# A change to a kernel

A Trainium2 kernel in raw Bass. Each change is traced through the code before it is run; then its result is given, and at the end why.

## The kernel

This version passes the check below. Parts that the changes do not touch are left out, as marked.

~~~python
from contextlib import ExitStack
import concourse.bass as bass
from concourse import mybir
F32 = mybir.dt.float32
F32R = mybir.dt.float32r
F16 = mybir.dt.float16
U32 = mybir.dt.uint32
I32 = mybir.dt.int32
BF16 = mybir.dt.bfloat16
ALU = mybir.AluOpType
ACT = mybir.ActivationFunctionType
AX = mybir.AxisListType.X
P = 128
BATCH, SEQ, C = 4, 512, 128
TOK = BATCH * SEQ
TILES = TOK // P
QT = SEQ // P
BLOCKS = TOK // 512
EPS = 1e-5
G, E = 8, 8
GTOK = TOK // G
CAP = (int(2.0 * GTOK / E) + 3) // 4 * 4
HID0 = 688
HCH = -(-HID0 // P)
HP = 8 * -(-HID0 // (8 * HCH))
HSZ = [min(HP, HID0 - HP * c) for c in range(HCH)]
SLOTS = E * CAP
# ... lines 28 to 35 left out
ICH = HID1 // P
# ... lines 37 to 46 left out
TILE_ORDER = [n // 2 + STATIC * (n % 2) for n in range(STATIC + SPARE)]
# ... lines 48 to 54 left out
POOL_UNITS = BLOCKS
OH_CHUNK = 8
# ... lines 57 to 74 left out
EARLY = 4 * SLOTS // HID1
SPLIT_ORDER = [("up", e) for e in range(EARLY)] + [("router", 0), ("up", E)] + [("up", e) for e in range(EARLY, E)] + \
              [("down", E)] + [("down", e) for e in range(E)]
FIRST_DOWN = SPLIT_ORDER.index(("down", E))
SPLITS = len(SPLIT_ORDER)
# ... lines 80 to 88 left out
def constants():
    import numpy as np
    t = np.zeros((P, CONST_N), np.float32)
    def part(name):
# ... lines 93 to 104 left out
    part("e_slots")[:] = SLOTS1 * np.arange(E)
    part("spare_slots")[:] = SLOTS1 * (STATIC - 1 - np.arange(E))
    part("e_id")[:] = np.arange(E)
    part("spare_id")[:] = np.arange(SPARE)
    part("rev")[:] = E - np.arange(E)
    lane = np.arange(P) % 32
    part("q_lo")[:, 0] = np.where(lane // HD == 1, -1.0, 0.0)
    part("k_lo")[:, 0] = np.where(lane // HD == 2, -1.0, np.where((lane == MROW) | (lane == MROW + 1), 1.0, 0.0))
    part("k_one")[:, 0] = np.where((lane == MROW) | (lane == MROW + 1), 1.0, 0.0)
# ... lines 114 to 131 left out
def program(nc, a, const, out):
    ctx = ExitStack()
    with ctx:
# ... lines 135 to 138 left out
        def over(name, under, skip, shape, dt):
            return nc.alloc_sbuf_tensor_at(name, shape, dt, offset=where[under] + skip)
        def sem(name):
            return ctx.enter_context(nc.semaphore(name))
        def sems(phase, names):
            return {n: sem(f"{phase}_{n}") for n in names.split()}
        K = sb("consts", [P, CONST_N])
        def const_part(name, rows=P):
            lo, hi = CONST_AT[name]
            return K[0:rows, lo:hi]
# ... lines 149 to 157 left out
        X = sb("X", [P, TILES, C])
        normed = sb("normed", [P, 2 * TOK])
        XN = normed[:, 0:TOK].rearrange("p (t c) -> p t c", t=TILES)
        XT = normed[:, TOK:2 * TOK]
        XTH = over("xt_high", "normed", 4 * TOK, [P, TOK], F32R)
# ... lines 163 to 171 left out
        lg, ex, raw, eq, key, m1, rest, m2, place = [te("r_" + n) for n in
                                                   "lg ex raw eq key m1 rest m2 place".split()]
        m1_b, m1c_b, m2_b = te("r_m1b", BF16), te("r_m1cb", BF16), te("r_m2b", BF16)
        top, sm, rs, km, gate1, gate2, some2 = [tt("t_" + n) for n in
                                                                   "top sm rs km gate1 gate2 some2".split()]
        w1t, w2t, e2t, dent = [tt("t_" + n) for n in "w1 w2 e2 den".split()]
        rw = sb("rw", [P, E])
        warena = sb("warena", [P, max(2 * (2 * HID0 + HCH * C), E1 * HID1)])
        aarena = sb("aarena", [P, max(10 * SEQ, E1 * HID1)], F32R)
        at = [(2 * HID0 + HCH * C) * n for n in range(2)]
# ... lines 182 to 188 stand in the diff
        ei = sb("ei", [P, E, G, CAP])
        eo = sb("eo", [P, G, E, CAP])
        ei_h = over("ei_high", "ei", 0, [P, E, G, CAP], F32R)
        w_l = [over(f"w_low{n}", "warena", 4 * o, [P, 2, HID0], F32R) for n, o in enumerate(at)]
        wo_l = [over(f"wo_low{n}", "warena", 4 * (o + 2 * HID0), [P, HCH, C], F32R) for n, o in enumerate(at)]
        hid0_f = normed[:, 0:RING0 * 512].rearrange("p (c s) -> p c s", c=RING0)
        hid0_l = over("hid0_low", "normed", 0, [P, RING0, 512], F32R)
        hid0_h = over("hid0_high", "normed", 4 * RING0 * 512, [P, RING0, 512], F32R)
# ... lines 197 to 203 left out
        u1 = sb("u1", [P, E1, HID1])
        d1 = sb("d1", [P, E1, ICH, C])
        u1l = over("u1_low", "u1", 0, [P, E1, HID1], F32R)
        d1l = over("d1_low", "d1", 0, [P, E1, ICH, C], F32R)
        ei_l = over("ei_low", "d1", 0, [P, E, G, CAP], F32R)
        u1h = over("u1_high", "aarena", 0, [P, E1, HID1], F32R)
        d1h = over("d1_high", "warena", 0, [P, E1, ICH, C], F32R)
        eo_f = eo[:, :, :, :].rearrange("p g e c -> p (g e c)")
        h1 = eo_f[0:RH + 1, 0:TOK]
        wide_f = wide[:, :, :].rearrange("p t s -> p (t s)")
        def wide_part(k, n):
            return wide_f[:, 1024 * k:1024 * k + n]
        hid_h = over("hid_high", "wide", 0, [P, RING, 512], F32R)
        hid_f = over("hid_full", "wide", 4 * RING * 512, [P, RING, 512], F32)
        hid_l = over("hid_low", "wide", 4 * RING * 512, [P, RING, 512], F32R)
        ei_f = ei[:, :, :, :].rearrange("p e g c -> p (e g c)")
        shared_t = cmb[:, :, :]
        yk = over("y_rows", "cmb", 0, [P, 4, 4, C], F32)
        oh_b = over("slot_in", "ei", 0, [P, PAIRS1, P], F16)
        oh_a = over("slot_block", "ei", 8192, [P, PAIRS1, TABLE], F16)
        y_t = over("y_turned", "ei", 0, [P, 2, 4, C], F32)
        x_t = over("x_rows", "ei", 12288, [P, 3, 4, C], F32)
        xh = over("x_high", "ei", 18432, [P, 2, 512], F32R)
        xl = over("x_low", "ei", 22528, [P, 2, 512], F32R)
        y_s = over("y_cols", "ei", 26624, [P, 2, 512], F32)
        spare_at = [("normed", 0), ("normed", 4 * TOK), ("cmb", 0)]
        spare_uh = [over(f"spare_uh{n}", u, o, [P, HID1], F32R) for n, (u, o) in enumerate(spare_at)]
        spare_ul = [over(f"spare_ul{n}", u, o + 2048, [P, HID1], F32R) for n, (u, o) in enumerate(spare_at)]
        spare_dh = [over(f"spare_dh{n}", u, o + 4096, [P, ICH, C], F32R) for n, (u, o) in enumerate(spare_at)]
        spare_dl = [over(f"spare_dl{n}", u, o + 6144, [P, ICH, C], F32R) for n, (u, o) in enumerate(spare_at)]
# ... lines 234 to 245 left out
        xn_d = nc.dram_tensor("xn_d", (TOK, C), F32).ap()
        y_d = nc.dram_tensor("y_d", ((STATIC + SPARE) * SLOTS1, C), F32).ap()
        awk, at = {}, 0
        for n, rows, cols in (("dq", KVL, C), ("uq", C, KVL), ("dkv", KVL, C), ("uk", C, KVL), ("uv", C, KVL),
                              ("o", C, C), ("q1", C, C), ("k1", C, C), ("v1", C, C), ("o1", C, C),
                              ("uqT", KVL, C), ("woT0", C, C), ("mqT", C, C), ("keffT", KVL, C), ("veff", KVL, C),
                              ("be1_rows", E1 * ICH, P), ("be2_rows", E1, C)):
            awk[n] = eo_f[0:rows, at:at + cols]
# ... lines 254 to 258 left out
        wv = sb("wv", [C, C])
        wqkv = sb("wqkv", [P, 3 * C])
        woT1 = sb("woT1", [C, C])
        bo_r = sb("bo_r", [1, C])
# ... lines 263 to 267 left out
        vtok = XN
# ... lines 269 to 274 left out
        o_T = over("o_T", "nm", 0, [P, 4 * P], F32)
        o_rows = ei_f[:, TOK:2 * TOK].rearrange("p (t c) -> p t c", t=TILES)
        kvT_t = eo_f[:, 0:4 * 2 * C].rearrange("p (s k d h) -> p s k d h", s=4, k=2, d=HD)
# ... lines 278 to 281 left out
        heads_d = nc.dram_tensor("heads_d", (BATCH, NH, SEQ, HD), F32).ap()
        orec = sb("orec", [P, 16])
        otmp = sb("otmp", [P, 16, HD])
        prepared = [(uqT, KVL, C), (woT0, C, C), (wq_rep[:, :, 0:3, :], C, C), (mqT, C, C), (keffT, KVL, C), (veff, KVL, C),
                    (wk_rep[:, :, 0:3, :], C, C), (wv[:, :], C, C)] + \
                   [(wqkv[:, C * n:C * n + C], C, C) for n in range(3)] + \
                   [(woT1[:, :], C, C), (be1c[:, :, :].rearrange("p e c -> p (e c)"), P, E1 * ICH), (be2c[:, :], P, E1)]
# ... lines 289 to 294 stand in the diff
        logits1 = experts_of(B[4], 0, TILES)
        ranks = experts_of(B[4], TILES * E, TILES + 1)
        table = B[4][:, (2 * TILES + 1) * E:(2 * TILES + 1) * E + TABLE]
        slot = experts_of(B[4], (2 * TILES + 1) * E + TABLE, TILES)
        gates_p, key_p = [experts_of(B[5], n * TILES * E, TILES) for n in range(2)]
        m12_p = experts_of(B[5], 2 * TILES * E, PAIRS1)
        m1_p, m2_p = [experts_of(B[5], n * TILES * E, TILES) for n in (2, 3)]
        b_p, a_p = [B[5][:, n * PAIRS1:(n + 1) * PAIRS1] for n in range(2)]
        token_p = B[5][:, 2 * PAIRS1:2 * PAIRS1 + TILES]
        x_in, ident_in, const_in, aw_in, f0_in, f1_in, consts_up, zeros_up, x_out = [
            sem(n) for n in "x_in ident_in const_in aw_in f0_in f1_in consts_up zeros_up x_out".split()]
        vec_self, pool_self = sem("vec_self"), sem("pool_self")
# ... lines 307 to 313 stand in the diff
        AT = ("v_ps v va a_full a_hi a_free mx_ps mx nm_hi nm nm_dma st exp pv os heads")
        MX = "qkv_ps qkv prod made sc_ps sub ex pv_free pv o o_out rows ot_ps ot out_ps x"
        PH = [sems("f0a", F0), sems("at0", AT), sems("f0b", F0),
              sems("f1", F1), sems("at1", MX)]
        PH.append(dict(PH[3]))
        for half, s in enumerate(PH):
            s["half"] = half
            s["split"] = {3: 0, 5: 1}.get(half)
            s["pass"] = {0: 0, 2: 1}.get(half)
            s["pass1"] = {3: 0, 5: 1}.get(half)
        PER1 = dict(xn_out=64, ones_row=1, h1_ps=4, h1=4, logits=1, shifted=1, ex=1, m=1, ranked=1, oh=PAIRS1 // OH_CHUNK, table=1, idx=1,
                    spare=1, dlt=1, tanh=1, up=ICH * UNITS1, silu=ICH * UNITS1, hi=UNITS1 - POOL_UNITS, rest_s=ICH * POOL_UNITS,
                    rest=ICH * (UNITS1 - POOL_UNITS), down=UNITS1, sh=BLOCKS, xg0=320, xg1=320, xg2=320, xt=15, xh=15, xl=15,
# ... lines 327 to 333 left out
        def head_products(queries, slot, q0, q1):
            n = q1 - q0
            q4 = queries.rearrange("p (q d) -> p q d", q=n).unsqueeze(3).to_broadcast([P, n, HD, NH])
            k4 = kvT_t[:, slot, 0, :, :].unsqueeze(1).to_broadcast([P, n, HD, NH])
            return prod[:, slot % 2, :].rearrange("p (q d k) -> p q d k", q=NH, d=HD)[:, q0:q1, :, :], q4, k4
        def expert_weights(n):
# ... lines 340 to 342 left out
            if which == "up":
                return u1[:, e, :], u1h[:, e, :], u1l[:, e, :]
            return [w[:, e, :, :].rearrange("p c o -> p (c o)") for w in (d1, d1h, d1l)]
        def nm_dmas(eng, s, units):
            for u, j in units:
                eng.wait_ge(s["nm"], u + 1)
                for part in range(2):
                    eng.dma_start(qs[j][MROW + part:MROW + part + 97:32, :].bitcast(F32), nm[:, part, :].bitcast(F32))\
                       .then_inc(s["nm_dma"], 16)
        @block.sync
        def _(sp):
# ... lines 354 to 373 left out
            def load_up(n, e):
                for k, w in enumerate(("w0", "w1")):
                    sp.dma_start(w_f[n][:, k, :], a[f"L0_ffn_{w}_kernel"][bass.ds(e, 1), :, :].rearrange("e m h -> m (e h)"))\
                      .then_inc(mx0[f"w_in{n}"], 16)
            def load_out(n, e):
                wo = a["L0_ffn_wo_kernel"][bass.ds(e, 1), :, :].rearrange("e h m -> (e h) m")
# ... lines 380 to 397 left out
            def mixing(s):
                with sp.Fori(0, BATCH) as i:
                    for n in range(4):
                        sp.wait_ge(s["o"], 4 * i + n + 1)
                        sp.dma_start(heads_d[bass.ds(i, 1), :, P * n:P * n + P, :].rearrange("b h p d -> p (b h) d"),
                                     o_all[:, bass.ds(4 * i + n, 1), :].rearrange("p t (h d) -> p (t h) d", h=NH))\
                          .then_inc(s["o_out"], 16)
                    sp.wait_ge(s["o_out"], 64 * i + 64)
                    rows = heads_d[bass.ds(i, 1), :, :, :].rearrange("b h s d -> (b h s d)")
                    sp.dma_start(o_rows[:, bass.ds(4 * i, 4), :], rows.rearrange("(t p c) -> p t c", p=P, c=C))\
                      .then_inc(s["rows"], 16)
            def mixture1(s):
                for q in range(BLOCKS):
                    sp.wait_ge(ln["xn"], TILES * s["half"] + 4 * q + 4)
                    sp.dma_start(xn_d.rearrange("(t p) c -> p t c", p=P)[:, 4 * q:4 * q + 4, :], XN[:, 4 * q:4 * q + 4, :])\
                      .then_inc(s["xn_out"], 16)
                def spare_weights(i):
                    r = i % SPARE_RING
                    e = sp.value_load(spare_e[0:1, i:i + 1], min_val=0, max_val=E - 1)
                    for dst, src in ((spare_uh, u1h), (spare_ul, u1l)):
                        sp.dma_start(dst[r][:, :].bitcast(F32), src[:, bass.ds(e, 1), :].rearrange("p e h -> p (e h)").bitcast(F32))\
                          .then_inc(s[f"sw{r}"], 16)
                    for dst, src in ((spare_dh, d1h), (spare_dl, d1l)):
                        sp.dma_start(dst[r][:, :, :].rearrange("p c o -> p (c o)").bitcast(F32),
                                     src[:, bass.ds(e, 1), :, :].rearrange("p e c o -> p (e c o)").bitcast(F32))\
                          .then_inc(s[f"sw{r}"], 16)
                def y_rows(v):
                    sp.wait_ge(s["taken"], n1(s, "taken", BLOCKS + v + 1))
                    rows = slice(SLOTS1 * TILE_ORDER[v], SLOTS1 * (TILE_ORDER[v] + 1))
                    sp.dma_start(y_d[rows, :].rearrange("(s p) c -> p s c", p=P), y_t[:, v % 2, :, :])\
# ... lines 428 to 430 left out
                sp.wait_ge(ln["xt_ps"], BLOCKS * (s["half"] + 1))
# ... lines 432 to 442 left out
            experts(PH[0])
            sp.dma_start(u1[:, 0:E, :], a[f1 + "We1"].rearrange("e c i -> c e i")).then_inc(f1_in, 16)
            sp.dma_start(u1[:, E, :], a[f1 + "Ws1"]).then_inc(f1_in, 16)
            maxima(PH[1])
            sp.wait_ge(PH[0]["down"], E)
            experts(PH[2])
            sp.wait_ge(PH[2]["up"], HCH * E)
# ... lines 450 to 452 left out
            mixture1(PH[3])
            mixing(PH[4])
            mixture1(PH[5])
            for q in range(4):
                sp.wait_ge(PH[5]["x"], n1(PH[5], "x", q + 1))
                sp.dma_start(out.rearrange("b (t p) c -> p (b t) c", p=P)[:, 4 * q:4 * q + 4, :],
                             X[:, 4 * q:4 * q + 4, :]).then_inc(x_out, 16)
            sp.wait_ge(x_out, 64)
        @block.gpsimd
        def _(pool):
            ch = Chain(pool, pool_self)
            pool.memset(ones_b[:, :], 1.0)
            pool.memset(ones[:, :], 1.0)
# ... lines 466 to 472 stand in the diff
                def pair(i, last=False):
                    for n in range(2):
                        e = E * s["pass"] + 2 * i + n
                        for k, (rows, c) in enumerate(((HP, slice(0, HCH - 1)), (HSZ[-1], slice(HCH - 1, HCH)))):
# ... lines 477 to 482 stand in the diff
                                pool.wait_ge(mx0["wh"], SPLITS0 * (e + 1) + k + 1)
# ... lines 484 to 495 stand in the diff
                pair(E // 2 - 1, last=True)
            def values(s):
                def fill(b, j):
                    pool.tensor_copy(va[j][:, :, :, 0:HD],
                                     vtok[:, bass.ds(4 * b, 4), 4 * HD * j:4 * HD * (j + 1)]
                                     .rearrange("p t (r d) -> p t r d", r=4)).then_inc(s["va"], 1)
# ... lines 502 to 513 left out
            def mixing(s):
# ... lines 515 to 519 left out
                def weigh(u, j):
# ... lines 521 to 523 left out
                    p4 = pr_t[:, j, :, :].unsqueeze(2).to_broadcast([P, NH, HD, NH])
                    v4 = kvT_t[:, j, 1, :, :].unsqueeze(1).to_broadcast([P, NH, HD, NH])
# ... lines 526 to 536 left out
                with pool.Fori(1, BATCH - 1) as i:
                    for n in range(4):
                        step(4 * i + n, n)
                for n in range(4):
                    step(12 + n, n, last=(n == 3))
                weigh(15, 3)
            def bias_row(s):
# ... lines 544 to 552 stand in the diff
                bias_row(s)
                for k in range(POOL_UNITS * ICH):
                    pool.wait_ge(s["silu"], n1(s, "silu", k + 1))
                    pool.tensor_tensor(hid_l[:, k % RING, :], hid_f[:, k % RING, :],
                                       hid_h[:, k % RING, :].bitcast(F32), ALU.subtract).then_inc(s["rest_s"], 1)
                pool.wait_ge(s["idx"], n1(s, "idx", 1))
                pool.wait_ge(s["xn_out"], n1(s, "xn_out", 16 * BLOCKS))
                for v in range(STATIC + SPARE):
                    if v >= 3:
                        pool.wait_ge(s["xt"], n1(s, "xt", v - 2))
                    for k in range(4):
                        pool.indirect_dma_start(x_t[:, v % 3, k, :], None, xn_d[:, :],
                                                bass.IndirectOffsetOnAxis(ap=idx_u[:, 4 * TILE_ORDER[v] + k:4 * TILE_ORDER[v] + k + 1],
                                                                          axis=0))\
                            .then_inc(s[f"xg{v % 3}"], 16)
                pool.wait_ge(s["y_out0"], n1(s, "y_out0", 16 * -(-(STATIC + SPARE) // 2)))
                pool.wait_ge(s["y_out1"], n1(s, "y_out1", 16 * ((STATIC + SPARE) // 2)))
                for g in range(GROUPS1):
                    if g >= 4:
                        pool.wait_ge(s["got"], n1(s, "got", g - 3))
                    for n in range(4):
                        col = TILES * (n % 2) + 2 * g + n // 2
# ... lines 575 to 583 stand in the diff
            mixture1(PH[3])
            mixing(PH[4])
            mixture1(PH[5])
        @block.scalar
        def _(act):
            roots = 0
            def norm_std(t0, t1):
                nonlocal roots
                roots += 1
                act.wait_ge(ln["var"], roots)
                act.activation(std[:, t0:t1], std[:, t0:t1], ACT.Sqrt).then_inc(ln["std"], 1)
            def norm(s):
                for q in range(4):
                    act.wait_ge(ln["xt_ps"], BLOCKS * s["half"] + q + 1)
                    dst = XT if s["split"] is None else XTH
                    act.activation(dst[:, 512 * q:512 * q + 512], B[q % 2], ACT.Copy).then_inc(ln["xt"], 1)
            def high_weights(first, last):
                for n in range(first, last):
# ... lines 602 to 604 left out
                    act.activation(hi, full, ACT.Copy).then_inc(split_h, 1)
            def take(k):
                dst, rows, cols = prepared[k]
                act.wait_ge(prep_ps, k + 1)
                src = B[k % 2][0:rows, 0:cols]
                if k in repeated:
                    src = src.rearrange("p (h d) -> p h d", h=NH).unsqueeze(2).to_broadcast([P, NH, 3, HD])
# ... lines 612 to 617 stand in the diff
                if not first:
                    act.wait_ge(f1_in, 16 * F1_LOADS)
                    high_weights(0, EARLY)
                if first:
                    act.wait_ge(zeros_up, 1)
                act.wait_ge(mx0["w_in0"], 32 + 16 * E * s["pass"])
# ... lines 624 to 631 stand in the diff
                act.sem_inc(s["eo"], 2)
                def outputs(i, n):
                    act.wait_ge(s["down"], 2 * i + n + 1)
                    act.activation(eo[:, :, bass.ds(2 * i + n, 1), :].rearrange("p g e c -> p g (e c)"),
                                   B[DOWN0[n]].rearrange("p (g c) -> p g c", g=G), ACT.Copy).then_inc(s["eo"], 1)
                def high(c, i, n, first, last):
                    if c < 2:
                        rows, cc = ((HP, slice(0, HCH - 1)), (HSZ[-1], slice(HCH - 1, HCH)))[c]
                        if c == 0:
                            act.wait_ge(mx0[f"wo_in{n}"], 32 * (i + 1) + 16 * E * s["pass"])
                        act.activation(wo_h[0:rows, n, cc, :], wo_s[n][0:rows, cc, :], ACT.Copy).then_inc(mx0["oh"], 1)
                    elif c == 2 and not (first and n == 0):
                        outputs(i if n else i - 1, 1 - n)
                    elif c in SPLIT_AT and not (last and n == 1):
                        if c == min(SPLIT_AT):
                            act.wait_ge(mx0[f"w_in{1 - n}"], 32 * (i + n + 1) + 16 * E * s["pass"])
                        hc = SPLIT_AT[c]
                        act.activation(w_h[:, :, hc], w_f[1 - n][:, :, hc], ACT.Copy).then_inc(mx0["wh"], 1)
                def pair(i, first=False, last=False):
                    for n in range(2):
                        for c in range(HCH):
# ... lines 653 to 659 left out
                            act.activation(hid0_h[0:m, ring, :], hid0_f[0:m, ring, :], ACT.Copy).then_inc(mx0["hh"], 1)
# ... lines 661 to 665 left out
                for g in range(G):
                    act.wait_ge(s["eot_ps"], g + 1)
                    act.activation(ei[:, g, :, :].rearrange("p a b -> p (a b)"), B[g % 2], ACT.Copy)\
                       .then_inc(s["eot"], 1)
                    if not first:
                        high_weights(EARLY + 2 * g, min(EARLY + 2 * g + 2, SPLITS))
# ... lines 672 to 674 left out
            def mixture1(s):
# ... lines 676 to 698 left out
                def inputs(w):
# ... lines 700 to 702 left out
                    act.activation(xh[:, w % 2, :], B[4], ACT.Copy).then_inc(s["xh"], 1)
# ... lines 704 to 721 left out
            def attention(s):
# ... lines 723 to 733 left out
                def step(u, j, base, do):
                    n = base
                    for x in range(8):
# ... lines 737 to 744 left out
                        if x == 1 and "o" in do:
                            act.wait_ge(s["pv"], u)
                            act.activation(osb, B[7], ACT.Copy).then_inc(s["os"], 1)
# ... lines 748 to 766 left out
                act.activation(osb, B[7], ACT.Copy).then_inc(s["os"], 1)
                norm_std(TILES - QT, TILES)
            def mixing(s):
# ... lines 770 to 782 left out
                def turned(b):
                    act.wait_ge(s["ot_ps"], b + 1)
                    act.activation(o_T[:, :], B[6], ACT.Copy).then_inc(s["ot"], 1)
# ... lines 786 to 811 left out
            mixing(PH[4])
            mixture1(PH[5])
        @block.vector
        def _(dve):
            ch = Chain(dve, vec_self)
            def bc(col, n=E):
                return col.unsqueeze(2).to_broadcast([P, TILES, n])
            def bce(row):
                return row.unsqueeze(1).to_broadcast([P, TILES, E])
# ... lines 821 to 828 left out
            def norm_stats(t0, t1):
# ... lines 830 to 837 left out
                dve.tensor_scalar(std[:, t0:t1], mv[:, t0:t1, 1], EPS, None, ALU.add).then_inc(ln["var"], 1)
            def norm_apply(t0, t1, part):
                dve.wait_ge(ln["std"], part)
                ch.step(dve.reciprocal(rstd[:, t0:t1], std[:, t0:t1]))
                for t in range(t0, t1):
                    dve.tensor_scalar(XN[:, t, :], X[:, t, :], mv[:, t, 0:1], rstd[:, t:t + 1], ALU.subtract, ALU.mult)\
                       .then_inc(ln["xn"], 1)
            def norm(s):
                for q in range(BLOCKS):
                    dve.wait_ge(ln["xt"], BLOCKS * s["half"] + q + 1)
                    cols = slice(512 * q, 512 * q + 512)
                    dve.tensor_tensor(XTL[:, cols], B[q % 2], XTH[:, cols].bitcast(F32), ALU.subtract)\
                       .then_inc(ln["xl"], 1)
            def softmax(s, lps, ex, raw, ready=1):
                dve.wait_ge(s["logits"], ready)
                ch.step(dve.tensor_reduce(top[:, :], lps, AX, ALU.max))
                dve.tensor_tensor(lg[:, :, :], lps, bc(top[:, :]), ALU.subtract).then_inc(s["shifted"], 1)
                dve.wait_ge(s["ex"], ready)
                ch.step(dve.tensor_reduce(sm[:, :], ex, AX, ALU.add))
                ch.step(dve.reciprocal(rs[:, :], sm[:, :]))
                ch.step(dve.tensor_tensor(raw, ex, bc(rs[:, :]), ALU.mult))
            def first_max(src, gate, one_hot, eq, key):
                ch.step(dve.tensor_reduce(gate[:, :], src, AX, ALU.max))
                ch.step(dve.tensor_tensor(eq, src, bc(gate[:, :]), ALU.is_equal))
                ch.step(dve.tensor_tensor(key, eq, bce(REV), ALU.mult))
                ch.step(dve.tensor_reduce(km[:, :], key, AX, ALU.max))
                ch.step(dve.tensor_tensor(one_hot, key, bc(km[:, :]), ALU.is_equal))
            def kept(ps, one_hot):
                ch.step(dve.scalar_tensor_tensor(one_hot[:, :, :], ps, float(CAP), one_hot[:, :, :], ALU.is_lt, ALU.mult))
            def place_of(ps, one_hot, at):
                return dve.scalar_tensor_tensor(at[:, :, :], ps, 1.0, one_hot[:, :, :], ALU.add, ALU.mult)
            def mixture0(s, first):
# ... lines 870 to 875 left out
                first_max(raw[:, :, :], gate1, m1[:, :, :], eq[:, :, :], key[:, :, :])
                ch.step(dve.scalar_tensor_tensor(rest[:, :, :], m1[:, :, :], 0.5, raw[:, :, :], ALU.is_lt, ALU.mult))
                first_max(rest[:, :, :], gate2, m2[:, :, :], eq[:, :, :], key[:, :, :])
                dve.tensor_copy(m1_b[:, :, :], m1[:, :, :])
                dve.tensor_copy(m2_b[:, :, :], m2[:, :, :]).then_inc(mx0["m1"], 1)
                dve.wait_ge(mx0["p1"], s["pass"] + 1)
                places = B[3][:, 0:TILES * E].rearrange("p (t e) -> p t e", e=E)
                kept(places, m1)
                dve.tensor_copy(m1c_b[:, :, :], m1[:, :, :]).then_inc(mx0["m1c"], 1)
                place_of(places, m1, place)
                ch.step(dve.tensor_scalar(some2[:, :], gate2[:, :], 0.0, None, ALU.is_gt))
                ch.step(dve.tensor_tensor(m2[:, :, :], m2[:, :, :], bc(some2[:, :]), ALU.mult))
                dve.wait_ge(mx0["p2"], s["pass"] + 1)
# ... lines 889 to 913 stand in the diff
                            m = HSZ[c]
                            k = 2 * HCH * i + HCH * n + c
                            ring = (HCH * n + c) % RING0
                            dve.wait_ge(s["gelu"], k + 1)
                            dve.tensor_tensor(hid0_f[0:m, ring, :], hid0_f[0:m, ring, :], B[2 + c % 2][0:m, :], ALU.mult)\
                               .then_inc(s["hid"], 1)
                            dve.wait_ge(mx0["hh"], E * HCH * s["pass"] + k + 1)
                            dve.tensor_tensor(hid0_l[0:m, ring, :], hid0_f[0:m, ring, :], hid0_h[0:m, ring, :].bitcast(F32),
                                              ALU.subtract).then_inc(mx0["rest"], 1)
                            if c in TURN:
                                at = 4 * i + 2 * n + TURN.index(c)
                                dve.wait_ge(s["ct_ps"], at + 1)
                                dve.tensor_copy(wide[:, bass.ds(at, 1), :].rearrange("p t s -> p (t s)"), B[5 + TURN.index(c)])\
# ... lines 927 to 933 left out
            def add_half(s, q, ps):
                dve.wait_ge(s["out"], q + 1)
                xq = X[:, 4 * q:4 * q + 4, :].rearrange("p t c -> p (t c)")
                ins = dve.scalar_tensor_tensor(xq, ps, 0.5, xq, ALU.mult, ALU.add)
# ... lines 938 to 942 left out
            def places1(s):
# ... lines 944 to 946 left out
                for k in (2, 3):
                    ch.step(dve.scalar_tensor_tensor(spares[:, :], count, float(k * SLOTS1), spares[:, :], ALU.is_gt, ALU.add))
                ch.step(dve.tensor_tensor(pre[:, :, :], BELOW, spares[:, :].unsqueeze(1).to_broadcast([P, E, E]), ALU.mult))
                ch.step(dve.tensor_reduce(spare_from[:, :], pre[:, :, :], AX, ALU.add))
                ch.step(dve.scalar_tensor_tensor(spare_off[:, :], spare_from[:, :], float(SLOTS1), SPARE_SLOTS, ALU.mult, ALU.add))
                ch.step(dve.scalar_tensor_tensor(place[:, :, :], ranks[:, 0:TILES, :], float(SLOTS1), bce(spare_off[:, :]),
                                                 ALU.is_ge, ALU.mult))
                ch.step(dve.tensor_tensor(slot, ranks[:, 0:TILES, :], place[:, :, :], ALU.add))
                ch.step(dve.tensor_tensor(slot, slot, bce(E_SLOTS), ALU.add))
                for m, at in ((m1, m1_p), (m2, m2_p)):
                    ins = dve.tensor_tensor(at, slot, m[:, :, :], ALU.mult)
                ch.step(ins)
                ch.step(dve.tensor_reduce(pos_f[:, :], m12_p, AX, ALU.add))
# ... lines 960 to 965 left out
                for n in range(0, PAIRS1, OH_CHUNK):
                    part = slice(n, n + OH_CHUNK)
                    t = n % TILES
                    def each(v, cols):
                        return v.unsqueeze(2).to_broadcast([P, OH_CHUNK, cols])
                    def every(v, cols):
                        return v.unsqueeze(1).to_broadcast([P, OH_CHUNK, cols])
                    ch.step(dve.tensor_tensor(oh_a[:, part, :], every(COLS[:, 0:TABLE], TABLE), each(a_p[:, part], TABLE), ALU.is_equal))
                    dve.tensor_tensor(oh_a[:, part, :], oh_a[:, part, :], each(token_p[:, t:t + OH_CHUNK], TABLE), ALU.mult)
                    dve.tensor_tensor(oh_b[:, part, :], every(COLS, P), each(b_p[:, part], P), ALU.is_equal).then_inc(s["oh"], 1)
                dve.wait_ge(s["table"], n1(s, "table", 1))
                dve.tensor_copy(idx_u[:, :], table).then_inc(s["idx"], 1)
            def spares1(s):
                def row(v):
                    return v.unsqueeze(1).to_broadcast([P, SPARE, E])
                i = SPARE_ID.unsqueeze(2).to_broadcast([P, SPARE, E])
                dve.tensor_tensor(spare_to[:, :], spare_from[:, :], spares[:, :], ALU.add)
# ... lines 983 to 989 left out
                dve.tensor_reduce(be1o[:, :, :], spare_w[:, :, :, :], AX, ALU.add)
# ... lines 991 to 993 left out
                dve.tensor_reduce(be2o[:, :], spare_m[:, :, :], AX, ALU.add).then_inc(s["spare"], 1)
            def mixture1(s):
# ... lines 996 to 1000 left out
                dve.tensor_tensor(m_b[:, 0:TILES, :], m1[:, :, :], m2[:, :, :], ALU.add).then_inc(s["m"], 1)
                dve.tensor_tensor(e2t[:, :], gate1[:, :], gate2[:, :], ALU.subtract).then_inc(s["dlt"], 1)
                places1(s)
                spares1(s)
                def low(w, c):
# ... lines 1006 to 1010 left out
                    dve.tensor_tensor(hid_l[:, ring, :], hid_f[:, ring, :], hid_h[:, ring, :].bitcast(F32),
                                      ALU.subtract).then_inc(s["rest"], 1)
# ... lines 1013 to 1019 left out
                def expert_out(w):
# ... lines 1021 to 1025 left out
                    dve.tensor_scalar(y_s[:, w % 2, :], B[6 + w % 2], bias(w), None, ALU.add).then_inc(s["ys"], 1)
                def take(w):
                    dve.wait_ge(s["turned"], n1(s, "turned", w + 1))
                    if w < BLOCKS:
                        xq = X[:, 4 * w:4 * w + 4, :].rearrange("p t c -> p (t c)")
                        dve.scalar_tensor_tensor(xq, B[5], 0.5, xq, ALU.mult, ALU.add).then_inc(s["taken"], 1)
# ... lines 1032 to 1036 left out
                def inputs(w):
                    dve.wait_ge(s["xh"], n1(s, "xh", w - BLOCKS + 1))
                    dve.tensor_tensor(xl[:, w % 2, :], B[4], xh[:, w % 2, :].bitcast(F32), ALU.subtract).then_inc(s["xl"], 1)
# ... lines 1040 to 1088 left out
            def attention(s):
# ... lines 1090 to 1095 left out
                def max_lo(n, u, j):
                    dve.wait_ge(s["nm_hi"], u + 1)
                    dve.scalar_tensor_tensor(nm[:, 1, :], B[6][0:4, :], -1.0, nm[:, 0, :].bitcast(F32),
                                             ALU.mult, ALU.subtract).then_inc(s["nm"], 1)
# ... lines 1100 to 1117 left out
                def heads_add(n, u, b, j):
# ... lines 1119 to 1122 left out
                    dve.tensor_tensor(xs, xs, o4, ALU.add).then_inc(s["heads"], 1)
# ... lines 1124 to 1169 left out
            def mixing(s):
                def outputs(u, j):
                    dve.wait_ge(s["pv"], u + 1)
                    p4 = pvp[:, j % 2, :].rearrange("p (q d k) -> p q d k", q=NH, d=HD)
                    dve.tensor_reduce(pvs[j % 2], p4, AX, ALU.add).then_inc(s["pv_free"], 1)
# ... lines 1175 to 1179 left out
                def step(u, j, score=True, exps=True, out=True):
# ... lines 1181 to 1193 left out
                    if exps:
                        ch.need(top_of)
                        m3 = hmax[:, last, :].unsqueeze(2).to_broadcast([P, NH, NH])
                        dve.tensor_tensor(sc_t[:, last, :, :], scores, m3, ALU.subtract).then_inc(s["sub"], 1)
# ... lines 1198 to 1204 left out
                def add_out(b):
                    dve.wait_ge(s["out_ps"], b + 1)
                    xq = X[:, bass.ds(4 * b, 4), :].rearrange("p t c -> p (t c)")
                    dve.tensor_tensor(xq, B[7], xq, ALU.add).then_inc(s["x"], 1)
# ... lines 1209 to 1236 left out
            mixture0(PH[0], True)
            attention(PH[1])
            mixture0(PH[2], False)
            mixture1(PH[3])
            mixing(PH[4])
            mixture1(PH[5])
        @block.tensor
        def _(pe):
# ... lines 1245 to 1255 left out
            def give(k):
                need, lhsT, rhs = gives[k]
                _, rows, cols = prepared[k]
                if need > 0:
                    pe.wait_ge(prep_sb, need)
                o = B[k % 2][0:rows, 0:cols]
# ... lines 1262 to 1266 left out
            def norm(s):
                for t in range(TILES):
                    pe.wait_ge(ln["xn"], TILES * s["half"] + t + 1)
                    if t % 4 == 0 and t >= 8:
                        pe.wait_ge(ln["xt"], BLOCKS * s["half"] + t // 4 - 1)
                        if s["split"] is not None:
                            pe.wait_ge(ln["xl"], BLOCKS * s["split"] + t // 4 - 1)
                    ins = pe.transpose(B[(t // 4) % 2][:, P * (t % 4):P * (t % 4) + P], XN[:, t, :], IDENT)
                    if t % 4 == 3:
                        ins.then_inc(ln["xt_ps"], 1)
            def xt_tile(t):
                return XT[:, P * t:P * t + P]
            def parts(out, wh, wl, xh, xl, start=True, stop=True):
                pe.matmul(out, wh, xh, start=start, stop=False)
                pe.matmul(out, wh, xl, start=False, stop=False)
                return pe.matmul(out, wl, xh, start=False, stop=stop)
            def mixture0(s, first):
# ... lines 1284 to 1287 left out
                for t in range(TILES):
                    pe.wait_ge(ln["xt"], BLOCKS * s["half"] + t // 4 + 1)
# ... lines 1290 to 1293 left out
                pe.wait_ge(mx0["m1"], s["pass"] + 1)
                ps = B[3][:, 0:TILES * E].rearrange("p (t e) -> p t e", e=E)
                pe.matmul(ps, upper_b[:, :], m1_b[:, :, :], start=True, stop=False, skip_group_check=True)
                pe.matmul(par(ps, 1), ones_b[:, :], par(m1_b[:, :, :], 0), start=False, stop=True,
                          skip_group_check=True).then_inc(mx0["p1"], 1)
                pe.wait_ge(mx0["m1c"], s["pass"] + 1)
# ... lines 1300 to 1303 left out
                    for j in range(2):
                        ins = pe.matmul(par(ps, k), ones_b[:, :], par(m1c_b[:, :, :], j), start=False,
                                        stop=(k == 1 and j == 1), skip_group_check=True)
                ins.then_inc(mx0["p2"], 1)
                for g in range(G):
                    if g >= 2:
                        pe.wait_ge(mx0["el"], G * s["pass"] + g - 1)
# ... lines 1311 to 1317 stand in the diff
                            pe.wait_ge(aw_in, 16 * 15)
                        for k in range(2 * g, min(2 * g + 2, len(gives))):
                            give(k)
                pe.wait_ge(mx0["el"], G * (s["pass"] + 1))
                def down(i, n, c):
                    if c == 0:
                        pe.wait_ge(s["eo"], 2 * i + n + 1)
                    if c in (0, HCH - 1):
                        pe.wait_ge(mx0["ol"], 2 * (E * s["pass"] + 2 * i + n) + 1 + (c > 0))
                    pe.wait_ge(mx0["rest"], HCH * (E * s["pass"] + 2 * i + n) + c + 1)
# ... lines 1328 to 1333 left out
                def pair(i, first=False):
                    for n in range(2):
                        xin = [v[:, bass.ds(2 * i + n, 1), :, :].rearrange("p e g c -> p (e g c)") for v in (ei_h, ei_l)]
                        for c in range(HCH):
                            m = HSZ[c]
                            hc = slice(HP * c, HP * c + m)
                            pe.wait_ge(s["hid"], 2 * HCH * i + HCH * n + c + 1)
                            if c % 2 == 0:
                                pe.wait_ge(mx0["wl"], SPLITS0 * (E * s["pass"] + 2 * i + n) + c // 2 + 1)
# ... lines 1343 to 1349 left out
                            if c in TURN:
                                k = TURN.index(c)
                                pe.wait_ge(mx0["cmb"], G * s["pass"] + 2 * i + n + 1)
                                for ep in range(EP):
                                    ins = pe.transpose(B[5 + k][:, P * ep:P * ep + P],
                                                       cmb[:, 2 * n + k, P * ep:P * ep + P], IDENT)
# ... lines 1356 to 1371 left out
                for g in range(G):
                    if g + 1 < G:
                        slots_turn(g + 1)
                    pe.wait_ge(s["eot"], g + 1)
                    for t in (2 * g, 2 * g + 1):
                        for ep in range(EP):
                            ins = pe.matmul(B[OUT0[t // 4]][:, P * (t % 4):P * (t % 4) + P],
                                            wide[:, t, P * ep:P * ep + P],
                                            ei[:, g, :, :].rearrange("p a b -> p (a b)")[:, P * ep:P * ep + P],
# ... lines 1381 to 1383 left out
            def mixture1(s):
                norm(s)
                pe.wait_ge(split_l, EARLY + 1)
                for q in range(BLOCKS):
                    pe.wait_ge(ln["xt"], BLOCKS * s["half"] + q + 1)
                    pe.wait_ge(ln["xl"], BLOCKS * s["split"] + q + 1)
                    if q >= 2:
                        pe.wait_ge(s["h1"], n1(s, "h1", q - 1))
                    cols = slice(512 * q, 512 * q + 512)
# ... lines 1393 to 1398 left out
                def inputs(w, c):
# ... lines 1400 to 1402 left out
                    if c == 0:
                        pe.wait_ge(s["xh"], n1(s, "xh", w - BLOCKS + 1))
                        pe.wait_ge(s["xl"], n1(s, "xl", w - BLOCKS + 1))
                    return xh[:, w % 2, :], xl[:, w % 2, :]
                def up(w, c):
# ... lines 1408 to 1413 left out
                    if i is None:
                        e = static_of(w)
                        wh, wl = u1h[:, e, h], u1l[:, e, h]
                    else:
# ... lines 1418 to 1420 left out
                        wh, wl = spare_uh[r][:, h], spare_ul[r][:, h]
                    parts(B[c], wh, wl, *x2).then_inc(s["up"], 1)
                def down(w, c):
# ... lines 1424 to 1432 left out
                    else:
                        pe.wait_ge(s["rest"], n1(s, "rest", k - ICH * POOL_UNITS + 1))
                    if spare_of(w) is None:
                        e = static_of(w)
                        wh, wl = d1h[:, e, c, :], d1l[:, e, c, :]
                    else:
                        r = spare_of(w) % SPARE_RING
                        wh, wl = spare_dh[r][:, c, :], spare_dl[r][:, c, :]
# ... lines 1441 to 1465 left out
                pe.wait_ge(split_l, FIRST_DOWN + 1)
# ... lines 1467 to 1483 left out
                for n in range(PAIRS1):
                    if n % OH_CHUNK == 0:
                        pe.wait_ge(s["oh"], n1(s, "oh", n // OH_CHUNK + 1))
# ... lines 1487 to 1491 left out
                pe.wait_ge(split_l, SPLITS)
# ... lines 1493 to 1510 left out
            def attention(s):
                norm(s)
                pe.wait_ge(prep_sb, len(gives))
                pe.wait_ge(ln["xt"], BLOCKS * (s["half"] + 1))
                def project(n, b, j, k):
# ... lines 1516 to 1518 left out
                    pe.matmul(B[projected(n)], w, XT[:, bass.ds(SEQ * b, SEQ)], start=True, stop=True).then_inc(s["a_full"], 1)
# ... lines 1520 to 1550 left out
                def rows(u, j, g):
# ... lines 1552 to 1631 left out
            def mixing(s):
                norm(s)
                def project(b):
                    pe.wait_ge(s["rows"], 16 * b + 16)
# ... lines 1636 to 1646 left out
                def queries(t):
                    pe.wait_ge(ln["xt"], BLOCKS * s["half"] + t // 4 + 1)
# ... lines 1649 to 1699 left out
~~~

## The check

Each version is built for the chip and then run in the instruction-level simulator with its race detector on. The run must end, and the outputs must be finite and agree with the reference within bounds. A version can fail by a data race, a semaphore race, a deadlock, NaN or inf, wrong values, a read of memory that it has not written, or a refusal by the build. The simulator fills memory that was never written with NaN and refuses most reads of bytes that still belong to an earlier tile. The race detector takes semaphore waits and drains, with what follows from them, as order. Queue order serves between TensorE's matmuls and transposes, except in the row-tile case below; on another engine it does not order a compute instruction's write after an earlier compute instruction's read, whatever the distance. It also counts as data races, when nothing orders them, two engines on one PSUM bank and 32-partition quadrant, reads included; two matmuls from different row tiles of one tiling mode into one bank and quadrant; and two Pool instructions in which different Q7 cores both read or both write the same 16 partitions, the cores being counted from each operand's start partition. A wait on an engine's compute instruction covers its earlier compute instructions. Most reads of SBUF or PSUM bytes last written under another tensor's name are refused, padding included.

## Change 1, to the kernel above

~~~diff
--- before.py
+++ after.py
@@ -182,7 +182,10 @@
         w_f = [warena[:, o:o + 2 * HID0].rearrange("p (k h) -> p k h", k=2) for o in at]
         wo_s = [warena[:, o + 2 * HID0:o + 2 * HID0 + HCH * C].rearrange("p (c m) -> p c m", c=HCH) for o in at]
         wide = sb("wide", [P, TILES, SLOTS])
+        wide_r = over("wide_r", "wide", 0, [P, TILES, SLOTS], F32R)
         cmb = sb("cmb", [P, 4, SLOTS])
+        XNH = over("xn_high", "cmb", 0, [P, TILES, C], F32R)
+        XNL = over("xn_low", "normed", 0, [P, TILES, C], F32R)
         XTL = over("xt_low", "cmb", 0, [P, TOK], F32R)
         wo_h = over("wo_high", "aarena", 4 * EARLY * HID1, [P, 2, HCH, C], F32R)
         w_h = over("w_high", "aarena", 4 * (EARLY * HID1 + 2 * HCH * C), [P, 2, HID0], F32R)
@@ -289,6 +292,7 @@
         repeated = (2, 6)
         pairs = [ctx.enter_context(nc.psum_tensor(f"banks{n}", [P, 2, 512], F32)) for n in range(4)]
         B = [pairs[n // 2][:, n % 2, :] for n in range(8)]
+        DISP_H, DISP_L = (B[5], B[6]), (B[7], B[2])
         pvs = [B[n][:, 0:NH * HD].rearrange("p (q d) -> p q d", q=NH) for n in range(2)]
         def experts_of(bank, at, n):
             return bank[:, at:at + n * E].rearrange("p (t e) -> p t e", e=E)
@@ -307,7 +311,7 @@
         prep_ps, prep_sb = sem("prep_ps"), sem("prep_sb")
         ln = sems("ln", "var std xn xt_ps xt xl")
         split_h, split_l, d1_in = sem("split_h"), sem("split_l"), sem("d1_in")
-        mx0 = sems("mx0", "w_in0 w_in1 wo_in0 wo_in1 wh wl oh ol m1 p1 m1c p2 gates gt cmb ei el hh rest")
+        mx0 = sems("mx0", "xh xlo w_in0 w_in1 wo_in0 wo_in1 wh wl oh ol m1 p1 m1c p2 gates gt cmb ei el hh rest")
         F0 = ("logits shifted ex disp disp_ps up gelu hid down eo eot_ps eot ct_ps ct out x")
         F1 = ("xn_out ones_row h1_ps h1 logits shifted ex m ranked oh table idx spare dlt tanh up silu hi rest_s rest down "
               "sh xg0 xg1 xg2 xt xh xl ys turned taken y_out0 y_out1 sw0 sw1 sw2 yg0 yg1 yg2 yg3 got x")
@@ -466,7 +470,15 @@
             pool.memset(wq_rep[:, :, :, :], 0.0)
             pool.memset(wk_rep[:, :, :, :], 0.0)
             pool.memset(m_b[:, TILES, :], 0.0).then_inc(zeros_up, 1)
+            def token_low(s):
+                for q in range(BLOCKS):
+                    pool.wait_ge(mx0["xh"], BLOCKS * s["pass"] + q + 1)
+                    pool.wait_ge(ln["xt_ps"], BLOCKS * s["half"] + q + 1)
+                    part = slice(4 * q, 4 * q + 4)
+                    pool.tensor_tensor(XNL[:, part, :], XN[:, part, :], XNH[:, part, :].bitcast(F32), ALU.subtract)\
+                        .then_inc(mx0["xlo"], 1)
             def first_low(s):
+                pool.wait_ge(mx0["gates"], s["pass"] + 1)
                 pool.wait_ge(mx0["wh"], SPLITS0 * (E * s["pass"] + 1))
                 pool.tensor_tensor(w_l[0][:, :, :], w_f[0], w_h[:, :, :].bitcast(F32), ALU.subtract).then_inc(mx0["wl"], SPLITS0)
             def low_parts(s):
@@ -477,6 +489,9 @@
                             pool.wait_ge(mx0["oh"], 2 * e + k + 1)
                             pool.tensor_tensor(wo_l[n][0:rows, c, :], wo_s[n][0:rows, c, :], wo_h[0:rows, n, c, :].bitcast(F32),
                                                ALU.subtract).then_inc(mx0["ol"], 1)
+                        if n == 0 and s["pass"] == 1:
+                            pool.tensor_tensor(u1l[:, bass.ds(i, 1), :], u1[:, bass.ds(i, 1), :],
+                                               u1h[:, bass.ds(i, 1), :].bitcast(F32), ALU.subtract).then_inc(split_l, 1)
                         if not (last and n == 1):
                             gate(4 * i + 2 * n + 2, 1 - n)
                             for k, hc in enumerate(SPLIT_AT.values()):
@@ -484,12 +499,14 @@
                                 pool.tensor_tensor(w_l[1 - n][:, :, hc], w_f[1 - n][:, :, hc], w_h[:, :, hc].bitcast(F32),
                                                    ALU.subtract).then_inc(mx0["wl"], 1)
                 def gate(t, half):
-                    rows = wide[:, bass.ds(t, 2), :].rearrange("p t (e c) -> p t e c", e=E)
+                    rows = wide_r[:, bass.ds(t, 2), :].bitcast(F32).rearrange("p t (e c) -> p t e c", e=E)
                     dst = cmb[:, 2 * half:2 * half + 2, :].rearrange("p t (e c) -> p t e c", e=E)
                     pool.tensor_tensor(dst, rows, rest[:, bass.ds(t, 2), :].unsqueeze(3).to_broadcast([P, 2, E, CAP]), ALU.mult)\
                         .then_inc(mx0["cmb"], 1)
                 pool.wait_ge(mx0["gt"], s["pass"] + 1)
                 pool.wait_ge(s["disp_ps"], G)
+                if s["pass"] == 1:
+                    pool.wait_ge(split_h, EARLY)
                 gate(0, 0)
                 with pool.Fori(0, E // 2 - 1) as i:
                     pair(i)
@@ -544,9 +561,12 @@
                 pool.wait_ge(ln["xt"], BLOCKS * s["half"] + 1)
                 pool.memset(h1[RH:RH + 1, :], 1.0).then_inc(s["ones_row"], 1)
             def split_weights():
-                for n in range(SPLITS):
+                for n in range(EARLY, SPLITS):
                     full, hi, lo = expert_weights(n)
                     pool.wait_ge(split_h, n + 1)
+                    if n >= EARLY + 4:
+                        q = min((n - EARLY) // 2 - 1, BLOCKS)
+                        pool.wait_ge(ln["xn"], TILES * PH[3]["half"] + 4 * q)
                     pool.tensor_tensor(lo, full, hi.bitcast(F32), ALU.subtract).then_inc(split_l, 1)
                 pool.wait_ge(split_l, SPLITS)
             def mixture1(s):
@@ -575,9 +595,11 @@
                         pool.indirect_dma_start(yk[:, g % 4, n, :], None, y_d[:, :],
                                                 bass.IndirectOffsetOnAxis(ap=pos_u[:, col:col + 1], axis=0))\
                             .then_inc(s[f"yg{g % 4}"], 16)
+            token_low(PH[0])
             first_low(PH[0])
             low_parts(PH[0])
             values(PH[1])
+            token_low(PH[2])
             first_low(PH[2])
             low_parts(PH[2])
             split_weights()
@@ -612,6 +634,9 @@
                 act.activation(dst, src, ACT.Copy).then_inc(prep_sb, 1)
             def mixture0(s, first):
                 norm(s)
+                for q in range(BLOCKS):
+                    act.wait_ge(ln["xn"], TILES * s["half"] + 4 * q + 4)
+                    act.activation(XNH[:, 4 * q:4 * q + 4, :], XN[:, 4 * q:4 * q + 4, :], ACT.Copy).then_inc(mx0["xh"], 1)
                 act.wait_ge(s["shifted"], 1)
                 act.activation(ex[:, :, :], lg[:, :, :], ACT.Exp).then_inc(s["ex"], 1)
                 act.activation(unused[:, :], IDENT[0:1, 0:1], ACT.Gelu_apprx_tanh)
@@ -624,8 +649,9 @@
                 act.activation(w_h[:, :, :], w_f[0], ACT.Copy).then_inc(mx0["wh"], SPLITS0)
                 for g in range(G):
                     act.wait_ge(s["disp_ps"], g + 1)
-                    act.activation(ei_h[:, :, g, :], B[5 + g % 2].rearrange("p (e c) -> p e c", e=E), ACT.Copy)\
-                       .then_inc(mx0["ei"], 1)
+                    act.activation(ei_h[:, :, g, :], DISP_H[g % 2].rearrange("p (e c) -> p e c", e=E), ACT.Copy)
+                    act.activation(ei_l[:, :, g, :], DISP_L[g % 2].rearrange("p (e c) -> p e c", e=E), ACT.Copy)\
+                       .then_inc(mx0["el"], 1)
                     if first:
                         for k in range(2 * g, min(2 * g + 2, len(prepared))):
                             take(k)
@@ -889,25 +915,19 @@
                 places = B[4][:, 0:TILES * E].rearrange("p (t e) -> p t e", e=E)
                 kept(places, m2)
                 ch.step(place_of(places, m2, key))
-                dve.tensor_tensor(place[:, :, :], place[:, :, :], key[:, :, :], ALU.add).then_inc(mx0["gates"], 1)
+                place_p = B[3][:, TILES * E:2 * TILES * E].rearrange("p (t e) -> p t e", e=E)
+                dve.tensor_tensor(place_p, place[:, :, :], key[:, :, :], ALU.add).then_inc(mx0["gates"], 1)
                 dve.wait_ge(mx0["gates"], s["pass"] + 1)
                 def gate_table():
                     ch.step(dve.tensor_tensor(m1[:, :, :], m1[:, :, :], bc(gate1[:, :]), ALU.mult))
                     ch.step(dve.tensor_tensor(m2[:, :, :], m2[:, :, :], bc(gate2[:, :]), ALU.mult))
                     dve.tensor_tensor(rest[:, :, :], m1[:, :, :], m2[:, :, :], ALU.add).then_inc(mx0["gt"], 1)
-                def low_inputs(g):
-                    dve.wait_ge(mx0["ei"], G * s["pass"] + g + 1)
-                    dve.tensor_tensor(ei_l[:, :, g, :], B[5 + g % 2].rearrange("p (e c) -> p e c", e=E),
-                                      ei_h[:, :, g, :].bitcast(F32), ALU.subtract).then_inc(mx0["el"], 1)
                 for t in range(TILES):
-                    dve.tensor_tensor(wide[:, t, :].rearrange("p (e c) -> p e c", e=E),
+                    dve.tensor_tensor(wide_r[:, t, :].rearrange("p (e c) -> p e c", e=E),
                                       IOTA.unsqueeze(1).to_broadcast([P, E, CAP]),
-                                      place[:, t, :].unsqueeze(2).to_broadcast([P, E, CAP]), ALU.is_equal).then_inc(s["disp"], 1)
-                    if t == 1:
+                                      place_p[:, t, :].unsqueeze(2).to_broadcast([P, E, CAP]), ALU.is_equal).then_inc(s["disp"], 1)
+                    if t == 9:
                         gate_table()
-                    if t % 2 and t > 1:
-                        low_inputs(t // 2 - 1)
-                low_inputs(G - 1)
                 with dve.Fori(0, E // 2) as i:
                     for n in range(2):
                         for c in range(HCH):
@@ -1311,7 +1331,9 @@
                     for k in range(2):
                         t = 2 * g + k
                         pe.wait_ge(s["disp"], t + 1)
-                        ins = pe.matmul(B[5 + g % 2], XN[:, t, :], wide[:, t, :], start=(k == 0), stop=(k == 1))
+                        pe.wait_ge(mx0["xlo"], BLOCKS * s["pass"] + t // 4 + 1)
+                        pe.matmul(DISP_H[g % 2], XNH[:, t, :], wide_r[:, t, :], start=(k == 0), stop=(k == 1))
+                        ins = pe.matmul(DISP_L[g % 2], XNL[:, t, :], wide_r[:, t, :], start=(k == 0), stop=(k == 1))
                     ins.then_inc(s["disp_ps"], 1)
                     if first:
                         if g == 0:
~~~

### Trace

1. The diff, hunk by hunk.
- Allocations: new F32R names `wide_r` over `wide`, `XNH` over `cmb` (2048 words, the bytes of `XTL`), `XNL` over `normed` at offset 0 (the bytes of `XN`, `hid0_f`, `hid0_l`).
- Banks: `DISP_H = (B[5], B[6])`, `DISP_L = (B[7], B[2])`.
- Semaphores: `mx0["xh"]`, `mx0["xlo"]` added.
- Pool: `token_low` writes `XNL`; `first_low` gains a wait on `gates`.
- Pool `pair`: in pass 1, `u1l[i]` is written at n == 0, raising `split_l`.
- Pool `gate` reads `wide_r`; pass 1 waits `split_h >= EARLY`.
- `split_weights` starts at `EARLY` and gains waits on `ln["xn"]`.
- `token_low` is called before each `first_low`.
- ScalarE: copies `XN` to `XNH`; evacuates both dispatch banks, raises `el`, no longer `ei`.
- VectorE: the sum goes to `place_p` in `B[3]`; `low_inputs` removed; one-hots go to `wide_r`; `gate_table` moves to t == 9.
- TensorE: two dispatch matmuls per tile, behind `xlo`.

2. Constants. TOK = 2048, TILES = 16, BLOCKS = 4, GTOK = 256, CAP = 64, SLOTS = 512. HID1 is not printed; `spare_ul` sits 2048 bytes after `spare_uh`, which fits HID1 = 512 and EARLY = 4. `SPLIT_ORDER` then has 4 + 2 + 4 + 1 + 8 = 19 entries. All new SBUF names are overlays, so space does not grow; `XNH` needs 8192 bytes per partition and `cmb` has 4 × 512 × 4 = 8192.

3. `token_low` overwrites `XN` in place. Who reads `XN` block q? ScalarE's new copy is covered by `xh >= 4·pass + q + 1`. The transposes in `norm` are covered by `ln["xt_ps"] >= 4·half + q + 1`: values 1..4 in PH[0], 9..12 in PH[2]. The dispatch matmul now reads `XNH` and `XNL` after `xlo >= 4·pass + t//4 + 1`, and `xlo` follows `xh`, so both are written. VectorE's write of `XN` precedes through `ln["xn"]` on ScalarE. The router matmul uses `XT`, the other half of `normed`; its lines are left out.

4. Later users of those bytes. `gate(0, 0)` writes `cmb` after `disp_ps >= G`, which follows the last matmul reading `XNH`. `hid0_f` over `XNL` is first written after an up matmul, which follows `pe.wait_ge(mx0["el"], G * (pass + 1))`. Pool's own reads of `XNH` end at `xlo`, which TensorE awaited before `disp_ps` reached 8. In pass 1 ScalarE's write of `XNH` follows its waits on `eot_ps` of PH[0], after the `cmb` transposes. These close by semaphores.

5. Dispatch banks. Group 0 uses B5 and B7, group 1 B6 and B2, group 2 B5 and B7 after `el >= 8·pass + 1`, group 7 B6 and B2 after `el >= 8·pass + 6`. `el` is on ScalarE's second copy and covers the first. It rises 8 per pass, as before. `ei` has no printed waiter left. Is B7 free in pass 1? ScalarE's last `osb` copy from `B[7]` precedes its `XNH` copy, so `xh` then `xlo` orders it. If B2 holds router logits, VectorE's read in `softmax` precedes `disp`, and ScalarE's Exp reads `lg` in SBUF. The `prep` banks are B0 and B1. Each group opens its own bank with `start=True`.

6. Values. Each slot holds one token at most, so the one-hot product selects `XNH` and `XNL` rows; 0 and 1 are exact. `ei_h + ei_l` equals the earlier split, since `XNL = XN − XNH`. Moving `gate_table` to t == 9 only delays `gt`, which Pool waits on.

7. `place_p` is B3 columns 128..256; `places` is columns 0..128. TensorE's writes to B3 end at `p1`, already awaited. The `p2` matmuls go to the bank VectorE reads as `B[4]` (lines 1300 to 1303 are left out). The write is fp32 with two SBUF inputs, legal for VectorE. The one-hot op has one PSUM input, within the limit of one that the Trainium skill's page "PSUM — Partial Sum Buffer" gives. `dve.wait_ge(gates)` orders write before read. The next TensorE write of B3, an up matmul, follows `el`, hence `disp` = 16. In pass 1 the `p1` matmul starts the bank afresh.

8. Names on `wide`. VectorE writes `wide_r`; TensorE and `gate` read `wide_r`. In the expert loop VectorE writes `wide[:, at, :]` for at = 0..15, whole rows, and the combine matmul reads `wide[:, t]` under that name. Does `wide[at]` overwrite a row `gate` still reads? `ct_ps >= at + 1` follows TensorE's wait `cmb >= 8·pass + 2i + n + 1`, the gate of those rows. Every read finds its own name.

9. `u1l` in Pool's `pair`, pass 1. Trips i = 0, 1, 2 and the last i = 3 give `split_l` = 4 = EARLY, so `split_weights` continues at 5 and ends at 19. `u1h[0..3]` is covered by `split_h >= EARLY`, raised by ScalarE before its `w_h` copy, so no cycle arises. `u1l` overwrites `u1` in place, after ScalarE's read. `w_h` and `wo_h` start at `4 * EARLY * HID1`, beyond these experts.

10. `split_weights` waits. n = 8, 9 give q = 1 and `xn >= 52`; n = 10 gives 56; n = 14 onward gives 64. These counts come from `norm_apply` for PH[3], after `out` and `std`. ScalarE raises `split_h` through its `eot` loop: g = 7 covers n = 18. Its Sqrt needs no `split_l`. TensorE's combine waits on `eot`; `split_l >= 5` is awaited after `norm`, and n = 4 carries no `xn` wait. No printed line closes a cycle. Between `split_weights` and later work Pool only runs later than before. The counts come from one engine in order, so each wait has one meaning.

11. `first_low` waiting on `gates`: VectorE raises `gates` after `p2`, which needs nothing from Pool beyond constants. `token_low` runs earlier and needs only `xh` and `xt_ps`. The chain ends.

12. Removed waits. `low_inputs` gave VectorE an order after ScalarE's `ei` copies; the expert loop begins with `gelu`, which follows them on ScalarE. `ei_l` over `d1` is now written by ScalarE after `disp_ps`; in both passes no earlier reader of `d1` exists except pass 0's up matmuls, which TensorE's later increments cover. The `d1` load follows `PH[2]["up"]`.

13. Builder legality. F32R outputs from VectorE, ScalarE and Pool, and F32R matmul pairs with 128-column weights and 512 output columns, fit one bank. The Trainium skill does not say whether an `is_equal` output may be F32R. Both operands of each new matmul share the dtype and were written under F32R names.

14. Weighing. No printed line yields a certain fault. The riskiest new access is Pool's in-place write of `XNL` over `XN`, closed by `pool.wait_ge(mx0["xh"], ...)` and `pool.wait_ge(ln["xt_ps"], ...)`. Next come B7 and B2 reuse, whose other users lie partly in omitted lines, and a possible builder refusal. The forecast is a pass.

Verdict before the run: it passes the check (chance of passing: 62 in 100).

### Result

The version passed the check. It also gave the right result on a Trainium2 chip.

## Why change 1 passed

A near version read memory that it had not written, or went out of bounds:

~~~text
RuntimeError: Attempt to read data for sbuf tensor wide (id: 47) accessed memory that's potentially conflicting with
  - wide_r_50 (line 140, 
~~~

From that version to this one:

~~~diff
--- before.py
+++ after.py
@@ -500,5 +500,5 @@
                                                    ALU.subtract).then_inc(mx0["wl"], 1)
                 def gate(t, half):
-                    rows = wide[:, bass.ds(t, 2), :].rearrange("p t (e c) -> p t e c", e=E)
+                    rows = wide_r[:, bass.ds(t, 2), :].bitcast(F32).rearrange("p t (e c) -> p t e c", e=E)
                     dst = cmb[:, 2 * half:2 * half + 2, :].rearrange("p t (e c) -> p t e c", e=E)
                     pool.tensor_tensor(dst, rows, rest[:, bass.ds(t, 2), :].unsqueeze(3).to_broadcast([P, 2, E, CAP]), ALU.mult)\
~~~

The change moves the one-hot table to a new name: VectorE writes `wide_r[:, t, :]`, an F32R overlay of `wide`. The deciding rule is the check's own, and the message shows it: most reads of SBUF or PSUM bytes last written under another tensor's name are refused, this one included.

Pool's `gate` is where it could break most easily. In the starting kernel `rows = wide[:, bass.ds(t, 2), :]` was safe because VectorE wrote the one-hots under `wide`. The near version kept that line, and its message pairs a read of `wide` (id 47) with `wide_r_50`. The instruction is not named; it is likely `gate(0, 0)`, Pool's first read of these rows. The passing line, `wide_r[:, bass.ds(t, 2), :].bitcast(F32)`, reads the same bytes under the writer's name.

TensorE's later read of `wide[:, t, ...]` holds because VectorE's `tensor_copy` rewrites rows `at` = 0..15 under `wide`, each after `ct_ps >= at + 1`, which follows the `cmb` count of the gate that read that row.

The other risk, `XNL` written in place over `XN`, is closed by Pool's waits on `mx0["xh"]` and `ln["xt_ps"]`.

Both names cover the same bytes, so the near version likely computes the same values on a chip; not run.

The trace in hindsight. Step 8 decided it: it matched `gate` and the dispatch and combine matmuls, as readers of `wide` and `wide_r`, to their writer's name. Step 14 ranked `XNL` first and left this out.

Step 9 is false in "`w_h` and `wo_h` start at `4 * EARLY * HID1`": only `wo_h` does; `w_h` starts at `4 * (EARLY * HID1 + 2 * HCH * C)`. The conclusion stands.

Steps 2 (HID1 = 512), 4 (first write of `hid0_f`), 5 (other users of B7, B2), 7 (bank of the `p2` matmuls) and 12 (the `d1` load) rested on left-out lines.

The pass shows that none of those gaps hides a fault the check sees, though it does not confirm the guesses themselves. It settles step 13's doubt: the build accepts an F32R `is_equal` output, and the chip run gave the right result.

To carry over. When a change makes a writer use a new overlay name for existing SBUF bytes, list every reader of those bytes on every engine and check that each reads under the name that wrote them last, with a `bitcast` where the dtype differs.
